# A change to a kernel

A Trainium2 kernel in Tile. Each change is traced through the code before it is run; then its result is given, and at the end why.

## The reference

~~~python
import numpy as np
import jax
import jax.numpy as jnp
def _softmax(x, axis=-1):
    return jax.nn.softmax(x, axis=axis)
def _gelu(x):
    return jax.nn.gelu(x, approximate=True)
def _silu(x):
    return jax.nn.silu(x)
def _sigmoid(x):
    return jax.nn.sigmoid(x)
def _layernorm(x, axis=-1, eps=1e-05):
    m = jnp.mean(x, axis=axis, keepdims=True)
    v = jnp.var(x, axis=axis, keepdims=True)
    return (x - m) / jnp.sqrt(v + eps)
def _scatter_add(tgt, idx, src, axis=0):
    return tgt.at[idx].add(src)
def _segment_sum(src, seg, n):
    return jax.ops.segment_sum(src, seg, n)
kernel_name = 'mk_seq_preln_d1_jaxref_r4_021d00'
def setup_inputs(seed: int=0):
    np.random.seed(seed)
    _w = jnp.asarray
    def _L0_attn_setup():
        import jax, jax.numpy as jnp
        import numpy as np
        B, L, D, H = (2, 512, 256, 16)
        C = D // H
        SCALE = 1.0 / np.sqrt(D).astype(np.float32)
        key = jax.random.key(seed)
        ks = jax.random.split(key, 5)
        return {'x': jax.random.normal(ks[0], (B, L, D), dtype=jnp.float32), 'w_qkv': jax.random.normal(ks[1], (3 * D, D), dtype=jnp.float32) * (1.0 / np.sqrt(D)), 'b_qkv': jax.random.normal(ks[2], (3 * D,), dtype=jnp.float32) * 0.02, 'w_o': jax.random.normal(ks[3], (D, D), dtype=jnp.float32) * (1.0 / np.sqrt(D)), 'b_o': jax.random.normal(ks[4], (D,), dtype=jnp.float32) * 0.02}
    _L0_attn_in = _L0_attn_setup()
    def _L0_ffn_setup():
        import jax, jax.numpy as jnp
        import numpy as np
        E = 8
        G = 4
        LG = 2
        TOPK = 2
        ROUTE_SCALE = 1.0
        def _grouped_mm(x, w, counts):
            counts = counts.astype(jnp.int32)
            if hasattr(jax.lax, 'ragged_dot'):
                return jax.lax.ragged_dot(x, w, counts)
            offs = jnp.cumsum(counts)
            eid = jnp.searchsorted(offs, jnp.arange(x.shape[0]), side='right')
            oh = jax.nn.one_hot(eid, w.shape[0], dtype=x.dtype)
            return jnp.einsum('nd,ne,edh->nh', x, oh, w)
        key = jax.random.key(seed)
        ks = jax.random.split(key, 8)
        bs, slen, dim, hid, shid = (2, 512, 256, 128, 256)
        std = 0.02
        return {'x': jax.random.normal(ks[0], (bs, slen, dim), jnp.float32), 'w_gate': jax.random.normal(ks[1], (E, dim), jnp.float32) * std, 'w1': jax.random.normal(ks[2], (E, dim, hid), jnp.float32) * std, 'w2': jax.random.normal(ks[3], (E, hid, dim), jnp.float32) * std, 'w3': jax.random.normal(ks[4], (E, dim, hid), jnp.float32) * std, 'sw1': jax.random.normal(ks[5], (shid, dim), jnp.float32) * std, 'sw2': jax.random.normal(ks[6], (dim, shid), jnp.float32) * std, 'sw3': jax.random.normal(ks[7], (shid, dim), jnp.float32) * std, 'expert_bias': jnp.zeros((E,), jnp.float32)}
    _L0_ffn_in = _L0_ffn_setup()
    _d = {'L0_attn_x': _L0_attn_in['x'], 'L0_attn_w_qkv': _L0_attn_in['w_qkv'], 'L0_attn_b_qkv': _L0_attn_in['b_qkv'], 'L0_attn_w_o': _L0_attn_in['w_o'], 'L0_attn_b_o': _L0_attn_in['b_o'], 'L0_ffn_w_gate': _L0_ffn_in['w_gate'], 'L0_ffn_w1': _L0_ffn_in['w1'], 'L0_ffn_w2': _L0_ffn_in['w2'], 'L0_ffn_w3': _L0_ffn_in['w3'], 'L0_ffn_sw1': _L0_ffn_in['sw1'], 'L0_ffn_sw2': _L0_ffn_in['sw2'], 'L0_ffn_sw3': _L0_ffn_in['sw3'], 'L0_ffn_expert_bias': _L0_ffn_in['expert_bias']}
    _x0 = _d['L0_attn_x']
    _d['L0_attn_x'] = jax.random.normal(jax.random.fold_in(jax.random.key(seed), 1), (4, 2048, 256), dtype=_x0.dtype)
    del _x0
    return _d
def reference(L0_attn_x, L0_attn_w_qkv, L0_attn_b_qkv, L0_attn_w_o, L0_attn_b_o, L0_ffn_w_gate, L0_ffn_w1, L0_ffn_w2, L0_ffn_w3, L0_ffn_sw1, L0_ffn_sw2, L0_ffn_sw3, L0_ffn_expert_bias):
    def _L0_attn_ref(x, w_qkv, b_qkv, w_o, b_o):
        import jax, jax.numpy as jnp
        import numpy as np
        B, L, D, H = (2, 512, 256, 16)
        C = D // H
        SCALE = 1.0 / np.sqrt(D).astype(np.float32)
        b, l, d = x.shape
        h, c = (H, d // H)
        qkv = jnp.einsum('bld,ed->ble', x, w_qkv) + b_qkv
        q, k, v = jnp.split(qkv, 3, axis=-1)
        q = q.reshape(b, l, h, c)
        k = k.reshape(b, l, h, c)
        v = v.reshape(b, l, h, c)
        attn = jax.nn.softmax(jnp.einsum('blhc,bmhc->bhlm', q, k) * SCALE, axis=-1)
        heads = jnp.einsum('bhlm,bmhc->blhc', attn, v).reshape(b, l, d)
        return jnp.einsum('bld,ed->ble', heads, w_o) + b_o + x
    def _L0_ffn_ref(x, w_gate, w1, w2, w3, sw1, sw2, sw3, expert_bias):
        import jax, jax.numpy as jnp
        import numpy as np
        E = 8
        G = 4
        LG = 2
        TOPK = 2
        ROUTE_SCALE = 1.0
        def _grouped_mm(x, w, counts):
            counts = counts.astype(jnp.int32)
            if hasattr(jax.lax, 'ragged_dot'):
                return jax.lax.ragged_dot(x, w, counts)
            offs = jnp.cumsum(counts)
            eid = jnp.searchsorted(offs, jnp.arange(x.shape[0]), side='right')
            oh = jax.nn.one_hot(eid, w.shape[0], dtype=x.dtype)
            return jnp.einsum('nd,ne,edh->nh', x, oh, w)
        bs, slen, dim = x.shape
        xf = x.reshape(-1, dim)
        N = xf.shape[0]
        logits = xf @ w_gate.T
        scores = jax.nn.softmax(logits.astype(jnp.float32), axis=-1)
        original = scores
        s = (scores + expert_bias).reshape(N, G, E // G)
        group_scores = jax.lax.top_k(s, 2)[0].sum(-1)
        top_groups = jax.lax.top_k(group_scores, LG)[1]
        keep = jnp.zeros((N, G), bool).at[jnp.arange(N)[:, None], top_groups].set(True)
        masked = jnp.where(keep[:, :, None], s, -jnp.inf).reshape(N, E)
        topk_idx = jax.lax.top_k(masked, TOPK)[1]
        weights = (jnp.take_along_axis(original, topk_idx, axis=1) * ROUTE_SCALE).astype(x.dtype)
        counts = jnp.bincount(topk_idx.reshape(-1), length=E)
        flat_idx = topk_idx.reshape(-1)
        routed_in = xf[flat_idx]
        routed_in = (routed_in.astype(jnp.float32) * weights.reshape(-1, 1)).astype(x.dtype)
        h = jax.nn.silu(_grouped_mm(routed_in, w1, counts)) * _grouped_mm(routed_in, w3, counts)
        routed_out = _grouped_mm(h, w2, counts)
        shared = jax.nn.silu(xf @ sw1.T) * (xf @ sw3.T) @ sw2.T
        out = shared.at[flat_idx].add(routed_out)
        return out.reshape(bs, slen, dim)
    x = L0_attn_x
    x = x + _L0_attn_ref(_layernorm(x, axis=-1), L0_attn_w_qkv, L0_attn_b_qkv, L0_attn_w_o, L0_attn_b_o)
    x = x + _L0_ffn_ref(_layernorm(x, axis=-1), L0_ffn_w_gate, L0_ffn_w1, L0_ffn_w2, L0_ffn_w3, L0_ffn_sw1, L0_ffn_sw2, L0_ffn_sw3, L0_ffn_expert_bias)
    return x
_drawn_inputs = setup_inputs
def setup_inputs(seed=0):
    import zlib
    import numpy as np
    out = dict(_drawn_inputs(seed))
    spreads = {'L0_ffn_expert_bias': (0.0, 0.8)}
    factors = {'L0_attn_w_qkv': 2.683,
     'L0_attn_b_qkv': 4.768,
     'L0_attn_b_o': 5.817,
     'L0_ffn_w_gate': 8.0,
     'L0_ffn_w1': 6.951,
     'L0_ffn_w2': 6.058,
     'L0_ffn_w3': 6.819,
     'L0_ffn_sw1': 6.758,
     'L0_ffn_sw2': 6.71,
     'L0_ffn_sw3': 6.699}
    for name, (base, spread) in spreads.items():
        noise = np.random.default_rng([zlib.crc32(name.encode()), seed]).standard_normal(out[name].shape)
        drawn = base * np.exp(spread * noise) if base else spread * noise
        out[name] = jnp.asarray(drawn.astype(out[name].dtype))
    for name, factor in factors.items():
        out[name] = (out[name] * factor).astype(out[name].dtype)
    return out
~~~

## The kernel

This version passes the check below.

~~~python
from contextlib import ExitStack
from collections import deque
import numpy as np
import concourse.bass as bass
import concourse.tile as tile
from concourse import mybir
F32 = mybir.dt.float32
F32R = mybir.dt.float32r
BF16 = mybir.dt.bfloat16
AF = mybir.ActivationFunctionType
ALU = mybir.AluOpType
AX = mybir.AxisListType
PSUM = bass.MemoryType.PSUM
DRAM = bass.MemoryType.DRAM
P = 128
D = 256
H = 16
C = 16
E = 8
HID = 128
QC = 512
TQ = QC // P
VW = 4 * (C + 1) + 15
EPS = 1e-5
SCALE = 1.0 / 16.0
BIG = 3e38
PACE = 0.55
CHAIN = 1
LWAIT = 1
PAT = ("S M1 X S M1 A M1 L X M1",)
def const_array(rows):
    cols, at, parts = {}, 0, []
    def put(name, a):
        nonlocal at
        a = np.broadcast_to(np.asarray(a, np.float32), (P, np.shape(a)[-1]))
        cols[name] = (at, at + a.shape[1])
        parts.append(a)
        at += a.shape[1]
    i = np.arange(P)
    put("ident", np.eye(P))
    put("ones", np.ones((P, P)))
    e = np.arange(E)
    put("tri8", (e[None, :] < e[:, None]).astype(np.float32).reshape(1, -1))
    g = np.arange(4)
    put("tri4", (g[None, :] < g[:, None]).astype(np.float32).reshape(1, -1))
    nt = rows // P
    put("rows", (2 * (np.arange(nt)[None, :, None] * P + i[:, None, None]) + np.arange(2)[None, None, :]).reshape(P, -1))
    return np.ascontiguousarray(np.concatenate(parts, 1)), cols
def pad_array(L):
    pad = np.zeros((32, L), np.float32)
    pad[15] = 1.0
    return pad
def body(tc, B, L, cols, x, wqkv, bqk, bv, wo, bo, wg, w1, w2, w3, sw1, sw2, sw3, ebias, cst, pad, out):
    nc = tc.nc
    V, S, G, T = nc.vector, nc.scalar, nc.gpsimd, nc.tensor
    nchunk = B * L // QC
    NT = B * L // P
    NK = L // P
    NKC = L // QC
    NPER = L // QC
    MXS = 2 * 4 * 2 * NKC // NK
    ctx = ExitStack()
    pool = lambda name, bufs=1, space=None: ctx.enter_context(
        tc.tile_pool(name=name, bufs=bufs, **({"space": space} if space else {})))
    cp = pool("const")
    sb = pool("sb")
    ps_st = pool("ps_st", 2, PSUM)
    ps_av = pool("ps_av", 1, PSUM)
    ps_m = pool("ps_m", 3, PSUM)
    dr = pool("dr", 1, DRAM)
    r2 = lambda a: a.rearrange("p a b -> p (a b)")
    def mtile(name):
        return ps_m.tile([P, 512], F32, tag="m", name=name)
    NOSYNC = mybir.DependencyInfo(mybir.DependencyClass.NoSync, mybir.DependencyReason.DATA)
    chain = [None]
    def core(ins):
        if CHAIN and chain[0] is not None:
            tc.add_manual_dep(ins.ins, chain[0], NOSYNC, reason="order")
        chain[0] = ins.ins.name
    def rows(t, c):
        return t[c * QC:(c + 1) * QC, :].rearrange("(t p) d -> p t d", p=P)
    def xtile(name):
        return sb.tile([P, TQ, D], F32, tag="x", name=name, bufs=3)
    def f4(name, dt=F32):
        return sb.tile([P, 2, QC], dt, tag="f4", name=name, bufs=3)
    def hl(name):
        return [sb.tile([P, 2, QC], F32R, tag="hl", name=f"{name}{q}", bufs=4) for q in "hl"]
    xin = {}
    def load_x(ch):
        xin[ch] = xtile(f"x_{ch}")
        nc.sync.dma_start(xin[ch], rows(x, ch))
    load_x(0)
    cs = cp.tile([P, cst.shape[1]], F32, tag="cs", name="cs")
    nc.scalar.dma_start(cs, cst)
    K = {n: cs[:, a:b] for n, (a, b) in cols.items()}
    ident = K["ident"]
    def weight(name, src, early=False):
        n = src.shape[1]
        tmp = sb.tile([P, 2, n], F32, tag="et" if early else "sth", name=f"wt_{name}", bufs=6 if early else 2)
        (nc.scalar if early else nc.sync).dma_start(tmp, src.rearrange("(t p) n -> p t n", p=P))
        h, l = [cp.tile([P, 2, n], F32R, tag=f"{name}{q}", name=f"{name}{q}") for q in "hl"]
        S.copy(r2(h), r2(tmp))
        V.tensor_tensor(r2(l), r2(tmp), r2(h).bitcast(F32), ALU.subtract)
        return h, l
    b_qk = cp.tile([P, 4], F32, tag="b_qk", name="b_qk")
    nc.scalar.dma_start(b_qk, bqk)
    w_k = weight("w_k", wqkv[:, 256:512], True)
    w_q = weight("w_q", wqkv[:, 0:256], True)
    w_v = weight("w_v", wqkv[:, 512:768], True)
    def small(name, src, shape):
        t = cp.tile(shape, F32, tag=name, name=name)
        nc.scalar.dma_start(t, src)
        return t
    def mm3(o, lhs, rhs, lsl, rsl):
        k = 0
        for t in range(2):
            for a, b in ((0, 0), (0, 1), (1, 0)):
                T.matmul(o, lhs[a][:, t, lsl], rhs[b][:, t, rsl], start=k == 0, stop=k == 5)
                k += 1
    kst = [cp.tile([P, L], F32R, tag=f"kst{i}", name=f"kst{i}") for i in range(4)]
    qst = [cp.tile([P, QC], F32R, tag=f"qst{i}", name=f"qst{i}") for i in range(6)]
    kd = [dr.tile([H, 64, L], F32, tag=f"kd{i}", name=f"kd{i}") for i in range(2)]
    qd = [dr.tile([H, 64, L], F32, tag=f"qd{i}", name=f"qd{i}") for i in range(2)]
    vd = [dr.tile([P, 4, NK, VW], F32, tag=f"vd{i}", name=f"vd{i}") for i in range(2)]
    ad = [dr.tile([H, 32, L], F32, tag=f"ad{i}", name=f"ad{i}") for i in range(2)]
    resd = dr.tile([B * L, D], F32, tag="resd", name="resd")
    nhalf = cp.tile([P, TQ], F32, tag="nhalf", name="nhalf")
    V.memset(nhalf, -0.5)
    def fill_rows(t, r0, h0, h1, tok=slice(0, L)):
        src = pad[r0:r0 + 16, tok]
        nc.sync.dma_start(t[h0:h1, 48:64, tok], src.unsqueeze(0).broadcast_to([h1 - h0, 16, src.shape[1]]))
    def layernorm(X, Y, name):
        st = sb.tile([P, TQ, 6], F32, tag="bnst", name=f"st_{name}", bufs=2)
        mv = sb.tile([P, TQ, 2], F32, tag="bnmv", name=f"mv_{name}", bufs=2)
        rs = sb.tile([P, 2, TQ], F32, tag="bnrs", name=f"rs_{name}", bufs=2)
        for i in range(TQ):
            V.bn_stats(st[:, i, :], X[:, i, :])
            V.bn_aggr(mv[:, i, :], st[:, i, :])
            yield
        V.tensor_scalar(rs[:, 0, :], mv[:, :, 1], EPS, None, ALU.add)
        G.tensor_tensor(rs[:, 0, :], rs[:, 0, :], nhalf, ALU.pow)
        yield
        V.scalar_tensor_tensor(rs[:, 1, :], mv[:, :, 0], -1.0, rs[:, 0, :], ALU.mult, ALU.mult)
        yield
        for i in range(TQ):
            S.activation(Y[:, i, :], X[:, i, :], AF.Identity, scale=rs[:, 0, i:i + 1], bias=rs[:, 1, i:i + 1])
            if i % 2:
                yield
    def to_channels(src, name, keep=None, alloc=None, fast=False):
        f = keep if keep is not None or fast else f4(f"f_{name}")
        h, l = hl(f"t_{name}")
        for c in range(2):
            pt = (alloc or mtile)(f"pt_{name}{c}")
            for i in range(TQ):
                T.transpose(pt[:, i * P:(i + 1) * P], src[:, i, c * P:(c + 1) * P], ident)
            if fast:
                S.copy(h[:, c, :], pt)
                V.tensor_tensor(l[:, c, :], pt, h[:, c, :].bitcast(F32), ALU.subtract)
                if keep is not None:
                    S.copy(f[:, c, :], pt)
            else:
                S.copy(f[:, c, :], pt)
                S.copy(h[:, c, :], f[:, c, :])
                G.tensor_tensor(l[:, c, :], f[:, c, :], h[:, c, :].bitcast(F32), ALU.subtract)
            yield
        return h, l
    mark = {}
    def wait(n):
        for _ in range(n):
            yield
    xTs = {}
    def qk_proj(b, c, m, alloc=None, fast=False):
        n = f"{b}_{c}_{m}"
        xT = xTs[b, c]
        w = w_k if m >= 2 else w_q
        tok = slice(c * QC, (c + 1) * QC)
        pp = (alloc or mtile)(f"pp_{n}")
        mm3(pp, w, xT, slice((m % 2) * P, (m % 2 + 1) * P), slice(0, QC))
        hi = sb.tile([P, QC], F32R, tag="hi", name=f"hi_{n}", bufs=2)
        lo = sb.tile([P, QC], F32R, tag="lo", name=f"lo_{n}", bufs=2)
        if fast:
            S.activation(hi, pp, AF.Identity, bias=b_qk[:, m:m + 1])
            V.scalar_tensor_tensor(lo, pp, b_qk[:, m:m + 1], hi.bitcast(F32), ALU.add, ALU.subtract)
        else:
            f = sb.tile([P, QC], F32, tag="qkf", name=f"qkf_{n}", bufs=2)
            S.activation(f, pp, AF.Identity, bias=b_qk[:, m:m + 1])
            S.copy(hi, f)
            mark["G"] = G.tensor_tensor(lo, f, hi.bitcast(F32), ALU.subtract).ins
        h0 = 8 * (m % 2)
        dst = (kd if m >= 2 else qd)[b % 2]
        for r, src in enumerate((hi, hi, lo) if m >= 2 else (hi, lo, hi)):
            nc.sync.dma_start(dst[h0:h0 + 8, 16 * r:16 * r + 16, tok], src.bitcast(F32))
    def v_proj(b, c, half, alloc=None):
        n = f"{b}_{c}_{half}"
        xT = xTs[b, c]
        pv = (alloc or mtile)(f"pv_{n}")
        for j in range(2):
            i = 2 * half + j
            mm3(pv[:, j * D:(j + 1) * D], xT, w_v, slice(i * P, (i + 1) * P), slice(0, D))
        vt = sb.tile([P, 4, 2, VW], F32, tag="vt", name=f"vt_{n}", bufs=2)
        G.memset(vt, 1.0)
        for j in range(2):
            S.copy(vt[:, :, j, 0:68].rearrange("p g (h c) -> p g h c", c=17)[:, :, :, 0:16],
                   pv[:, j * D:(j + 1) * D].rearrange("p (g h c) -> p g h c", g=4, c=16))
        k0 = c * TQ + 2 * half
        nc.sync.dma_start(vd[b % 2][:, :, k0:k0 + 2, :], vt)
    xls = {}
    def norm(b, c):
        n = f"{b}_{c}"
        xls[b, c] = sb.tile([P, TQ, D], F32, tag="xn", name=f"xl_{n}", bufs=2)
        yield from layernorm(xin[b * NPER + c], xls[b, c], f"a{n}")
    def turn(b, c, alloc=None, fast=False):
        xTs[b, c] = yield from to_channels(xls[b, c], f"x{b}_{c}", alloc=alloc, fast=fast)
    def residual(b, c):
        ch = b * NPER + c
        X, xl = xin.pop(ch), xls.pop((b, c))
        for i in range(TQ):
            G.tensor_tensor(X[:, i, :], X[:, i, :], xl[:, i, :], ALU.add)
            G.tensor_tensor(X[:, i, :], X[:, i, :], b_o, ALU.add)
            yield
        nc.sync.dma_start(rows(resd, ch), X)
    def qkv(b, c):
        load_x(b * NPER + c)
        yield
        yield from norm(b, c)
        yield from turn(b, c)
        yield
        for m in (2, 3, 0, 1):
            qk_proj(b, c, m)
            yield
        for half in range(2):
            v_proj(b, c, half)
            yield
        yield from residual(b, c)
        del xTs[b, c]
    oh = cp.tile([P, NT, 2, E], BF16, tag="oh", name="oh")
    wgt = cp.tile([P, NT, 2], F32, tag="wgt", name="wgt")
    def route(ch, x2T):
        n = f"{ch}"
        r = lambda nm, shape, dt=F32: sb.tile(shape, dt, tag="r_" + nm, name=f"{nm}_{n}", bufs=1)
        lgT = mtile(f"lgT_{n}")
        for t in range(2):
            for i in range(TQ):
                T.matmul(lgT[32 * i:32 * i + 32, 0:P], w_g[:, t, :], x2T[:, t, i * P:(i + 1) * P],
                         start=t == 0, stop=t == 1, tile_position=(0, 32 * i))
        lgs = r("lgs", [P, P])
        S.copy(lgs, lgT[:, 0:P])
        yield
        lg = mtile(f"lg_{n}")
        T.transpose(lg[:, 0:P], lgs, ident)
        l3 = lg[:, 0:P].rearrange("p (t e) -> p t e", e=32)[:, :, 0:E]
        b3 = lambda a, w=E: a.unsqueeze(2).broadcast_to([P, TQ, w])
        mx = r("mx", [P, TQ])
        V.tensor_reduce(mx, l3, AX.X, ALU.max)
        sc = r("sc", [P, TQ, E])
        V.tensor_tensor(sc, l3, b3(mx), ALU.subtract)
        S.activation(sc, sc, AF.Exp)
        yield
        sm = r("sm", [P, TQ])
        V.tensor_reduce(sm, sc, AX.X, ALU.add)
        V.reciprocal(sm, sm)
        V.tensor_tensor(sc, sc, b3(sm), ALU.mult)
        sel = r("sel", [P, TQ, E])
        V.tensor_tensor(sel, sc, e_b.unsqueeze(1).broadcast_to([P, TQ, E]), ALU.add)
        gs = r("gs", [P, TQ, 4])
        s4 = sel.rearrange("p t (g k) -> p t g k", k=2)
        V.tensor_tensor(gs, s4[:, :, :, 0], s4[:, :, :, 1], ALU.add)
        yield
        def rank(val, w, tri, nm):
            gt = r("gt" + nm, [P, TQ, w, w])
            eq = r("eq" + nm, [P, TQ, w, w])
            rk = r("rk" + nm, [P, TQ, w])
            a = val.unsqueeze(2).broadcast_to([P, TQ, w, w])
            o = val.unsqueeze(3).broadcast_to([P, TQ, w, w])
            V.tensor_tensor(gt, a, o, ALU.is_gt)
            V.tensor_tensor(eq, a, o, ALU.is_equal)
            V.tensor_tensor(eq, eq, tri.rearrange("p (a b) -> p a b", a=w).unsqueeze(1).broadcast_to([P, TQ, w, w]), ALU.mult)
            yield
            V.tensor_tensor(gt, gt, eq, ALU.add)
            V.tensor_reduce(rk, gt, AX.X, ALU.add)
            return rk
        rg = yield from rank(gs, 4, K["tri4"], "4")
        kp = r("kp", [P, TQ, 4])
        V.tensor_scalar(kp, rg, 1.5, None, ALU.is_lt)
        k8 = r("k8", [P, TQ, 4, 2])
        V.tensor_tensor(k8, s4, kp.unsqueeze(3).broadcast_to([P, TQ, 4, 2]), ALU.mult)
        kn = r("kn", [P, TQ, 4])
        V.tensor_scalar(kn, kp, -1.0, BIG, ALU.add, ALU.mult)
        V.tensor_tensor(k8, k8, kn.unsqueeze(3).broadcast_to([P, TQ, 4, 2]), ALU.add)
        yield
        rk = yield from rank(k8.rearrange("p t g k -> p t (g k)"), E, K["tri8"], "8")
        yield
        tsl = slice(ch * TQ, (ch + 1) * TQ)
        tm = r("tm", [P, TQ, 2, E])
        for j in range(2):
            V.tensor_scalar(oh[:, tsl, j, :], rk, float(j), None, ALU.is_equal)
        V.tensor_tensor(tm, oh[:, tsl], sc.unsqueeze(2).broadcast_to([P, TQ, 2, E]), ALU.mult)
        V.tensor_reduce(wgt[:, tsl, :], tm, AX.X, ALU.add)
        yield
    ah = cp.tile([P, 2, HID], F32R, tag="ah", name="ah")
    al = cp.tile([P, 2, HID], F32R, tag="al", name="al")
    abT = cp.tile([P, E, 8], F32, tag="abT", name="abT")
    acc8 = cp.tile([8, D], F32, tag="acc8", name="acc8")
    x8 = cp.tile([P, 2, 8], F32, tag="x8", name="x8")
    def tables():
        with tc.issue_after(mark["G"]):
            G.memset(ah.bitcast(F32), 0.0)
            G.memset(al.bitcast(F32), 0.0)
        aT = sb.tile([P, 2, E, 8], F32, tag="aT8", name="aT8", bufs=1)
        bT = sb.tile([P, E, 8], F32, tag="bT8", name="bT8", bufs=1)
        wes = {}
        def load(e):
            wes[e] = sb.tile([P, 2, 2, HID], F32, tag="sth", name=f"we_{e}", bufs=2)
            for q in range(2):
                nc.sync.dma_start(wes[e][:, q], (w1, w3)[q][e].rearrange("(t p) n -> p t n", p=P))
        load(0)
        for e in range(E):
            if e + 1 < E:
                load(e + 1)
            yield from wait(3)
            pa = mtile(f"ta{e}")
            for q in range(2):
                for t in range(2):
                    T.matmul(pa[:, 8 * q:8 * q + 8], wes[e][:, q, t, :], x8[:, t, :], start=t == 0, stop=t == 1)
            S.copy(aT[:, 0, e, :], pa[:, 0:8])
            S.copy(bT[:, e, :], pa[:, 8:16])
        yield
        G.tensor_copy(aT[:, 1], aT[:, 0])
        G.tensor_tensor(abT, bT, aT[:, 0], ALU.mult)
        yield from wait(2)
        pt = mtile("tb")
        T.transpose(pt[:, 0:P], aT.rearrange("p d e j -> p (d e j)"), ident)
        for d in range(2):
            r0 = 64 * d
            S.copy(ah[r0:r0 + 64, d, :], pt[r0:r0 + 64, 0:P])
            V.tensor_tensor(al[r0:r0 + 64, d, :], pt[r0:r0 + 64, 0:P], ah[r0:r0 + 64, d, :].bitcast(F32), ALU.subtract)
        yield
    def moe():
        r = lambda nm, shape, dt=F32: sb.tile(shape, dt, tag="m_" + nm, name=f"m_{nm}", bufs=1)
        big = lambda nm, shape: sb.tile(shape, F32, tag="x", name=f"m_{nm}", bufs=3)
        cs_ = r("cs", [P, E])
        V.tensor_reduce(cs_, oh.rearrange("p t s e -> p e (t s)"), AX.X, ALU.add)
        pc = mtile("m_pc")
        T.matmul(pc[:, 0:E], K["ones"], cs_, start=True, stop=True)
        st = r("st", [P, 2, E + 1])
        G.memset(st, 0.0)
        V.tensor_copy(st[:, 0, 1:E + 1], pc[:, 0:E])
        cur = 0
        for d in (1, 2, 4):
            o, c = st[:, 1 - cur], st[:, cur]
            V.tensor_copy(o[:, 0:d + 1], c[:, 0:d + 1])
            V.tensor_tensor(o[:, d + 1:], c[:, d + 1:], c[:, 1:E + 1 - d], ALU.add)
            cur = 1 - cur
        cum = st[:, cur]
        NR = 2 * NT
        of = oh.rearrange("p t s e -> p (t s) e")
        wf = wgt.rearrange("p t s -> p (t s)")
        wsq = r("wsq", [P, NR])
        G.tensor_tensor(wsq, wf, wf, ALU.mult)
        oj = big("oj", [P, NR, E])
        G.tensor_tensor(oj, of, wsq.unsqueeze(2).broadcast_to([P, NR, E]), ALU.mult)
        ge = sb.tile([P, NR, E + 1], F32, tag="vst", name="m_ge", bufs=2)
        V.tensor_tensor(ge, K["rows"].unsqueeze(2).broadcast_to([P, NR, E + 1]),
                        cum.unsqueeze(1).broadcast_to([P, NR, E + 1]), ALU.is_ge)
        oe = big("oe", [P, NR, E])
        V.tensor_tensor(oe, ge[:, :, 0:E], ge[:, :, 1:E + 1], ALU.subtract)
        w_2 = [sb.tile([P, 4, D], F32, tag="x1", name=f"m_w2{h}", bufs=2) for h in range(2)]
        for h in range(2):
            nc.sync.dma_start(w_2[h], w2[4 * h:4 * h + 4].rearrange("e p n -> p e n"))
        yield
        pg = ps_av.tile([P, QC], F32, tag="av", name="pg")
        GR = 8
        NG = NR // GR
        ows, oTs, ths = {}, {}, {}
        def pick(g):
            sl = slice(g * GR, (g + 1) * GR)
            ob = sb.tile([P, GR, E, 8], BF16, tag="vt", name=f"ob_{g}", bufs=2)
            ow = ows[g] = sb.tile([P, GR, E, 8], F32, tag=("qkf", "lo")[g % 2], name=f"ow_{g}", bufs=2)
            ee = oe[:, sl, :].unsqueeze(3).broadcast_to([P, GR, E, 8])
            V.tensor_tensor(ob, ee, of[:, sl, :].unsqueeze(2).broadcast_to([P, GR, E, 8]), ALU.mult)
            G.tensor_tensor(ow, ee, oj[:, sl, :].unsqueeze(2).broadcast_to([P, GR, E, 8]), ALU.mult)
            pt = mtile(f"mo_{g}")
            obf = ob.rearrange("p r e j -> p (r e j)")
            for q in range(GR // 2):
                T.matmul(pt[:, q * P:(q + 1) * P], obf[:, q * P:(q + 1) * P], identb, start=True, stop=True)
            oT = oTs[g] = sb.tile([P, GR // 2, P], F32R, tag="hi", name=f"oT_{g}", bufs=2)
            V.tensor_copy(r2(oT), pt)
        def hidden(g):
            oT = oTs.pop(g)
            pu = ps_st.tile([P, 2, QC], F32, tag="st", name=f"mu_{g}")
            for q in range(4):
                for h, a in enumerate((ah, al)):
                    T.matmul(pu[:, q // 2, (q % 2) * 256:(q % 2 + 1) * 256], oT[:, q, :], r2(a), start=h == 0, stop=h == 1)
            th = ths[g] = sb.tile([P, GR, HID], F32, tag="et", name=f"mth_{g}", bufs=6)
            r0 = g * GR
            for q in range(4):
                S.activation(th[:, q, :], pu[:, 0, q * HID:(q + 1) * HID], AF.Sigmoid, scale=wf[:, r0 + q:r0 + q + 1])
            V.tensor_tensor(th[:, 4:8, :], pu[:, 1, :].rearrange("p (q h) -> p q h", q=4),
                            wf[:, r0 + 4:r0 + 8].unsqueeze(2).broadcast_to([P, 4, HID]), ALU.mult)
            S.activation(r2(th[:, 4:8, :]), r2(th[:, 4:8, :]), AF.Sigmoid)
        def gather(g):
            th, ow = ths.pop(g), ows.pop(g)
            for q in range(GR):
                ri = g * GR + q
                T.matmul(pg[:, 0:64], th[:, q, :], ow[:, q].rearrange("p e j -> p (e j)"),
                         start=ri == 0, stop=ri == NR - 1)
        for g in range(NG + 2):
            if g < NG:
                pick(g)
            if 1 <= g <= NG:
                hidden(g - 1)
            if g >= 2:
                gather(g - 2)
            yield
        gb = r("gb", [P, E, 8])
        V.tensor_tensor(gb, pg[:, 0:64].rearrange("p (e j) -> p e j", e=E), abT, ALU.mult)
        pr = mtile("m_pr")
        for e in range(E):
            T.matmul(pr[0:8, 0:D], gb[:, e, :], w_2[e // 4][:, e % 4, :], start=e == 0, stop=e == E - 1)
        V.tensor_tensor(acc8, pr[0:8, 0:D], acc8, ALU.add)
        nc.sync.dma_start(out[0:8, :], acc8)
        yield
    def heads_in(b, c, nh, aT, ahl, eng, lag):
        n = f"{b}_{c}"
        w = H * QC // P
        s1 = sb.tile([P, w], F32, tag="s1", name=f"s1_{n}", bufs=1)[0:nh * QC // w, :]
        tok = slice(c * QC, (c + 1) * QC)
        nc.sync.dma_start(s1, ad[b % 2][0:nh, 16, tok].rearrange("h (a n) -> h a n", n=w))
        parts = [(t, min(P, 16 * nh - P * t)) for t in range(2) if 16 * nh > P * t]
        for t, np_ in parts:
            nc.sync.dma_start(aT[0:np_, t, :], ad[b % 2][8 * t:8 * t + np_ // 16, 0:16, tok])
        yield from wait(1 + lag)
        V.reciprocal(s1, s1)
        rd = dr.tile([H * QC], F32, tag="rd", name=f"rd_{n}", bufs=2)
        nc.sync.dma_start(rd[0:nh * QC].rearrange("(p n) -> p n", n=w), s1)
        rb = f4(f"rb_{n}")
        for t, np_ in parts:
            nc.sync.dma_start(rb[0:np_, t, :], rd[8 * t * QC:(8 * t + np_ // 16) * QC].rearrange("(h q) -> h q", q=QC)
                              .unsqueeze(1).broadcast_to([np_ // 16, 16, QC]))
        yield from wait(3 + lag)
        for t, np_ in parts:
            eng.tensor_tensor(aT[0:np_, t, :], aT[0:np_, t, :], rb[0:np_, t, :], ALU.mult)
            S.copy(ahl[0][0:np_, t, :], aT[0:np_, t, :])
            eng.tensor_tensor(ahl[1][0:np_, t, :], aT[0:np_, t, :], ahl[0][0:np_, t, :].bitcast(F32), ALU.subtract)
    def post_a(b, c, ahl=None):
        ch = b * NPER + c
        n = f"{b}_{c}"
        fast = ahl is not None
        R = xtile(f"res_{n}")
        nc.sync.dma_start(R, rows(resd, ch))
        if not fast:
            ahl = hl(f"at_{n}")
            yield from heads_in(b, c, H, f4(f"aT_{n}"), ahl, G, 3 if b == B - 1 else 0)
            yield from wait(2)
        x1 = sb.tile([P, TQ, D], F32, tag="x1", name=f"x1_{n}", bufs=2)
        for half in range(2):
            po = mtile(f"po_{n}_{half}")
            for j in range(2):
                i = 2 * half + j
                mm3(po[:, j * D:(j + 1) * D], ahl, W["w_o"], slice(i * P, (i + 1) * P), slice(0, D))
            V.tensor_tensor(r2(x1[:, 2 * half:2 * half + 2, :]), po, r2(R[:, 2 * half:2 * half + 2, :]), ALU.add)
            yield
        x2 = sb.tile([P, TQ, D], F32, tag="xn", name=f"x2_{n}", bufs=2)
        yield from layernorm(x1, x2, f"b{n}")
        x2T = f4(f"x2T_{n}")
        x2hl = yield from to_channels(x2, f"x2{n}", keep=x2T, fast=fast)
        return ch, n, x1, x2T, x2hl
    last = {}
    def post_first(b, c):
        n = f"{b}_{c}l"
        last["ahl"] = hl(f"at_{n}")
        yield from heads_in(b, c, H - 4, f4(f"aT_{n}"), last["ahl"], G, 3)
    def last_heads(ao):
        pt = mtile("lh0")
        for i in range(TQ):
            T.transpose(pt[:, i * P:(i + 1) * P], ao[:, i * P:(i + 1) * P], ident)
        p4 = pt.rearrange("p (t h w) -> p t h w", t=TQ, w=32)
        rc = sb.tile([P, TQ, 4], F32, tag="rc", name="rc", bufs=1)
        at = sb.tile([P, TQ, P], F32, tag="qkf", name="lh_at", bufs=2)
        G.memset(at, 0.0)
        V.reciprocal(rc, p4[:, :, :, 16])
        V.tensor_tensor(at[:, :, 64:].rearrange("p t (h c) -> p t h c", c=16), p4[:, :, :, 0:16],
                        rc.unsqueeze(3).broadcast_to([P, TQ, 4, 16]), ALU.mult)
        pt = mtile("lh1")
        for i in range(TQ):
            T.transpose(pt[:, i * P:(i + 1) * P], at[:, i, :], ident)
        h, l = last["ahl"]
        S.copy(h[64:, 1, :], pt[64:, :])
        V.tensor_tensor(l[64:, 1, :], pt[64:, :], h[64:, 1, :].bitcast(F32), ALU.subtract)
    def post_b(ch, n, x1, x2T, x2hl, rt, eng=G):
        hT = f4(f"hT_{n}")
        hhl = hl(f"hT_{n}")
        for m in range(2):
            pa = mtile(f"pa_{n}_{m}")
            mm3(pa, W["s_1"], x2hl, slice(m * P, (m + 1) * P), slice(0, QC))
            th = sb.tile([P, QC], F32, tag="sth", name=f"th_{n}_{m}", bufs=2)
            S.activation(th, pa, AF.Tanh, scale=0.5)
            if eng is G:
                yield
            V.scalar_tensor_tensor(th, th, 1.0, pa, ALU.add, ALU.mult)
            yield
            next(rt, None)
            yield
            pb = mtile(f"pb_{n}_{m}")
            mm3(pb, W["s_3"], x2hl, slice(m * P, (m + 1) * P), slice(0, QC))
            V.scalar_tensor_tensor(hT[:, m, :], pb, 0.5, th, ALU.mult, ALU.mult)
            S.copy(hhl[0][:, m, :], hT[:, m, :])
            eng.tensor_tensor(hhl[1][:, m, :], hT[:, m, :], hhl[0][:, m, :].bitcast(F32), ALU.subtract)
            yield
            next(rt, None)
            yield
        yield
        for half in range(2):
            pd = mtile(f"pd_{n}_{half}")
            for j in range(2):
                i = 2 * half + j
                mm3(pd[:, j * D:(j + 1) * D], hhl, W["s_2"], slice(i * P, (i + 1) * P), slice(0, D))
            xv = r2(x1[:, 2 * half:2 * half + 2, :])
            V.tensor_tensor(xv, pd, xv, ALU.add)
            yield
        if ch == 0:
            S.copy(acc8, x1[0:8, 0, :])
            nc.sync.dma_start(out[8:P, :], x1[8:P, 0, :])
            nc.sync.dma_start(out[P:QC, :].rearrange("(t p) d -> p t d", p=P), x1[:, 1:, :])
        else:
            nc.sync.dma_start(rows(out, ch), x1)
    def both(a, b):
        live = [a, b]
        while live:
            for g in list(live):
                try:
                    next(g)
                except StopIteration:
                    live.remove(g)
            yield
    def post(b, c):
        end = b * NPER + c == nchunk - 1
        p = yield from post_a(b, c, last.get("ahl") if end else None)
        ch, x2T = p[0], p[3]
        rt = route(ch, x2T)
        next(rt)
        if ch == 0:
            G.tensor_copy(x8, x2T[:, :, 0:8])
            if B == 1:
                queue.append(tables())
        if not end:
            yield
            yield from post_b(*p, rt)
            yield from rt
        else:
            for _ in rt:
                pass
            yield from both(moe(), post_b(*p, iter(()), V))
    queue = deque()
    def pump(k=1):
        while k > 0 and queue:
            try:
                next(queue[0])
                k -= 1
            except StopIteration:
                queue.popleft()
    def drain(gen=None):
        while queue and (gen is None or gen in queue):
            pump()
    units = [(b, g, c) for b in range(B - 1) for g in range(4) for c in range(NPER)]
    units += [(B - 1, g, c) for h in range(2) for g in range(4) for c in range(h * NPER // 2, (h + 1) * NPER // 2)]
    fresh = [u == 0 or units[u][:2] != units[u - 1][:2] for u in range(len(units))]
    kset = np.cumsum(fresh) - 1
    vst = {}
    def kq(u, p):
        return kst[2 * int(kset[u] % 2) + p], qst[2 * (u % 3) + p]
    def load_k(u, cols):
        b, g, c = units[u]
        for p in range(2):
            h = 4 * g + 2 * p
            nc.sync.dma_start(kq(u, p)[0][:, cols].bitcast(F32), kd[b % 2][h:h + 2, :, cols].rearrange("h r n -> (h r) n"))
    def load_unit(u, keys=True):
        b, g, c = units[u]
        for p in range(2):
            h = 4 * g + 2 * p
            nc.sync.dma_start(kq(u, p)[1].bitcast(F32),
                              qd[b % 2][h:h + 2, :, c * QC:(c + 1) * QC].rearrange("h r n -> (h r) n"))
        if keys and fresh[u]:
            load_k(u, slice(0, L))
    def load_v(u):
        b, g, c = units[u]
        if fresh[u]:
            vst[kset[u]] = sb.tile([P, NK, VW], F32, tag="vst", name=f"vst_{kset[u]}", bufs=2)
            mark["D"] = nc.sync.dma_start(vst[kset[u]], vd[b % 2][:, g]).ins
    later = deque()
    qz = []
    def mx_stream():
        for u in range(len(units)):
            ms = sb.tile([P, 4, TQ, NKC], F32, tag="ms", name=f"ms_{u}", bufs=2)
            for kc in range(NKC):
                for p in range(2):
                    kt_, qt_ = kq(u, p)
                    for qt in range(TQ):
                        for j in range(2):
                            pm = mtile(f"mx_{u}_{kc}{p}{qt}{j}")
                            r0 = 64 * j
                            keys = slice(kc * QC, (kc + 1) * QC)
                            if u == 0:
                                T.matmul(pm, qz[p][:, j, qt * P:(qt + 1) * P], kt_[:, keys], start=True, stop=True)
                            else:
                                core(T.matmul(pm, qt_[r0:r0 + 63, qt * P:(qt + 1) * P], kt_[r0:r0 + 63, keys],
                                              start=True, stop=True))
                            mark["V"] = V.tensor_reduce(ms[:, 2 * p + j, qt, kc:kc + 1], pm, AX.X, ALU.max).ins
                            if (p, qt, kc, j) == (1, TQ - 1, NKC - 1, 1):
                                finish_mx(u, ms)
                            yield
    def finish_mx(u, ms):
        mm = sb.tile([P, 4 * TQ], F32, tag="mm", name=f"mm_{u}", bufs=2)
        V.tensor_reduce(mm, ms.rearrange("p h q k -> p (h q) k"), AX.X, ALU.max)
        def tr():
            pt = mtile(f"mt_{u}")
            ins = T.transpose(pt[0:4 * TQ, 0:P], mm, ident).ins
            mr = sb.tile([4 * TQ, P], F32R, tag="mr", name=f"mr_{u}", bufs=2)
            S.activation(mr, pt[0:4 * TQ, 0:P], AF.Copy, scale=-1.0)
            for p in range(2):
                qt_ = kq(u, p)[1]
                for j in range(2):
                    r0, h = 64 * j + 63, 2 * p + j
                    nc.sync.dma_start(qt_[r0:r0 + 1, :].bitcast(F32).rearrange("o (a n) -> o a n", n=P),
                                      mr[TQ * h:TQ * h + TQ, :].bitcast(F32))
            return ins
        later.append((LWAIT, tr))
    def finish_unit(u, av):
        b, g, c = units[u]
        if u == len(units) - 1:
            ao = sb.tile([P, QC], F32, tag="ao", name=f"ao_{u}", bufs=2)
            S.copy(ao, av)
            last_heads(ao)
            return
        ao = sb.tile([P, QC], F32, tag="ao", name=f"ao_{u}", bufs=2)
        S.copy(ao, av)
        nc.sync.dma_start(ad[b % 2][4 * g:4 * g + 4, :, c * QC:(c + 1) * QC].rearrange("h r n -> (h r) n"), ao)
    pair = []
    def alloc(name):
        if not pair:
            t = ps_st.tile([P, 2, QC], F32, tag="st", name=name)
            pair.extend((t[:, 1, :], t[:, 0, :]))
        return pair.pop()
    def run(gen):
        for _ in gen:
            pass
    def front(c, alloc=alloc):
        run(turn(0, c, alloc, fast=c < 2))
        qk_proj(0, c, 2, alloc, fast=c == 0)
        load_k(0, slice(c * QC, (c + 1) * QC))
    def proj(c, *ms):
        for m in ms:
            qk_proj(0, c, m, alloc)
    def v_pair(c):
        for half in range(2):
            v_proj(0, c, half, alloc)
    def maxima(n):
        for _ in range(n):
            next(mxs)
    load_x(1)
    fill_rows(kd[0], 0, 0, 4)
    fill_rows(qd[0], 16, 0, 4, slice(0, QC))
    load_x(2)
    for i in range(2):
        qz.append(sb.tile([P, 2, QC], F32R, tag="et", name=f"qz{i}", bufs=6))
        V.memset(r2(qz[i]).bitcast(F32), 0.0)
    mxs = mx_stream()
    run(norm(0, 0))
    run(norm(0, 1))
    front(0, mtile)
    qk_proj(0, 0, 0, mtile, fast=True)
    load_unit(0, keys=False)
    for p in range(2):
        for j in range(2):
            r0 = 64 * j
            S.copy(qz[p][r0:r0 + 48, j, :], qst[p][r0:r0 + 48, :].bitcast(F32))
    b_o = small("b_o", bo.partition_broadcast(P), [P, D])
    bvc = small("bvc", bv, [P, 2])
    wob = sb.tile([P, 2, QC], F32, tag="et", name="wob", bufs=6)
    nc.scalar.dma_start(wob[:, :, 0:D], wo.rearrange("(t p) n -> p t n", p=P))
    G.tensor_copy(wob[:, :, D:D + P], bvc.unsqueeze(2).broadcast_to([P, 2, P]))
    pb0 = mtile("bo")
    for t in range(2):
        T.matmul(pb0[:, :D], wob[:, t, D:D + P], wob[:, t, 0:D], start=t == 0, stop=t == 1)
    V.tensor_tensor(b_o, pb0[:, :D], b_o, ALU.add)
    norm2 = norm(0, 2)
    for _ in range(5):
        next(norm2)
    front(1)
    run(residual(0, 0))
    load_x(3)
    run(norm2)
    proj(0, 3, 1)
    v_pair(0)
    maxima(16)
    front(2)
    proj(1, 0, 1)
    fill_rows(qd[0], 16, 0, 4, slice(QC, L))
    load_unit(1)
    proj(1, 3)
    v_pair(1)
    run(residual(0, 1))
    run(norm(0, 3))
    maxima(16)
    front(3)
    v_pair(2)
    run(residual(0, 2))
    maxima(16)
    v_pair(3)
    run(residual(0, 3))
    load_v(0)
    proj(2, 0, 1, 3)
    maxima(16)
    mt = later.popleft()[1]()
    with tc.issue_after(mt):
        proj(3, 0, 1, 3)
    for c in range(4):
        del xTs[0, c]
    def setup():
        yield
        for i in range(2):
            h = 0 if i else 4
            with tc.issue_after(mark["D"]):
                fill_rows(kd[i], 0, h, H)
                fill_rows(qd[i], 16, h, H)
            yield
        with tc.issue_after(mark["G"]):
            G.memset(w_g, 0.0)
            G.tensor_copy(identb, ident)
        nc.sync.dma_start(w_g[:, :, 0:E], wg.rearrange("(t p) n -> p t n", p=P))
        nc.sync.dma_start(e_b, ebias.partition_broadcast(P))
        for n, src in (("w_o", wo), ("s_1", sw1), ("s_3", sw3), ("s_2", sw2)):
            with tc.issue_after(mark["S"]), tc.issue_after(mark["V"]):
                W[n] = weight(n, src)
            yield
    W = {}
    w_g = cp.tile([P, 2, 32], F32, tag="w_g", name="w_g")
    e_b = cp.tile([P, E], F32, tag="e_b", name="e_b")
    identb = cp.tile([P, P], BF16, tag="identb", name="identb")
    LEAD = max(1, NK // 4)
    for _ in range(LEAD * MXS):
        next(mxs, None)
    chain[0] = None
    ready = []
    av = None
    def do_av():
        nonlocal av
        while ready:
            u, kt, es = ready.pop(0)
            if kt == 0:
                av = ps_av.tile([P, QC], F32, tag="av", name=f"av_{u}")
            b, g, c = units[u]
            for q in range(4):
                core(T.matmul(av[32 * q:32 * q + 32, :], vst[kset[u]][:, kt, 17 * q:17 * q + 32], es[q // 2][:, q % 2, :],
                              start=kt == 0, stop=kt == NK - 1, tile_position=(0, 32 * q)))
            if kt == NK - 1:
                finish_unit(u, av)
                if b == B - 1 and g == 3 and u < len(units) - 1:
                    queue.append(post(b, c))
                if u == len(units) - 2:
                    queue.append(post_first(B - 1, NPER - 1))
    nqkv = {}
    credit = [0.0]
    queue.append(setup())
    for u, (b, g, c) in enumerate(units):
        if u % 4 == 0:
            w = u % (4 * NPER) // 4
            if b + 1 < B and w < NPER:
                nqkv[b + 1] = qkv(b + 1, w)
                queue.append(nqkv[b + 1])
            if b and w < NPER:
                queue.append(post(b - 1, w))
            if B > 1 and b == B - 1 and w == 0:
                queue.append(tables())
        for kt in range(NK):
            es = []
            for op in PAT[kt % len(PAT)].split():
                if op == "S":
                    p = len(es)
                    kt_, qt_ = kq(u, p)
                    st = ps_st.tile([P, 2, QC], F32, tag="st", name=f"st_{u}_{kt}_{p}")
                    for j in range(2):
                        r0 = 64 * j
                        core(T.matmul(st[:, j, :], kt_[r0:r0 + 64, kt * P:(kt + 1) * P], qt_[r0:r0 + 64, :], start=True, stop=True))
                    et = sb.tile([P, 2, QC], F32, tag="et", name=f"et_{u}_{kt}_{p}", bufs=6)
                    mark["S"] = S.activation(et, st, AF.Exp, scale=SCALE).ins
                    es.append(et)
                elif op[0] == "M":
                    for _ in range(int(op[1:]) * MXS // 4):
                        next(mxs, None)
                elif op == "A":
                    do_av()
                elif op == "L":
                    for _ in range(len(later)):
                        left, run = later.popleft()
                        if left <= 0:
                            run()
                        else:
                            later.append((left - 1, run))
                elif op == "X":
                    credit[0] += 2.0 if u >= len(units) - 2 else PACE
                    while credit[0] >= 1:
                        credit[0] -= 1
                        pump(1)
            ready.append((u, kt, es))
            if kt == NK - LEAD - 1 and u + 2 < len(units):
                if units[u + 2][0] != units[u][0] and units[u + 2][0] in nqkv:
                    drain(nqkv[units[u + 2][0]])
                load_unit(u + 2)
            if kt == NK // 2 and u + 1 < len(units):
                load_v(u + 1)
    drain()
    do_av()
    while later:
        later.popleft()[1]()
    queue.append(post(B - 1, NPER - 1))
    drain()
    ctx.close()
def _layout(inputs, B, L):
    f = lambda n: np.ascontiguousarray(inputs[n])
    cst, cols = const_array(B * L)
    a = {
        "x": f("L0_attn_x").reshape(B * L, D),
        "wqkv": f("L0_attn_w_qkv").T,
        "bqk": f("L0_attn_b_qkv")[:512].reshape(4, P).T,
        "bv": f("L0_attn_b_qkv")[512:].reshape(2, P).T,
        "wo": f("L0_attn_w_o").T,
        "bo": f("L0_attn_b_o"),
        "wg": f("L0_ffn_w_gate").T,
        "w1": f("L0_ffn_w1"),
        "w2": f("L0_ffn_w2"),
        "w3": f("L0_ffn_w3"),
        "sw1": f("L0_ffn_sw1").T,
        "sw2": f("L0_ffn_sw2").T,
        "sw3": f("L0_ffn_sw3").T,
        "ebias": f("L0_ffn_expert_bias"),
        "cst": cst,
        "pad": pad_array(L),
    }
    return {k: np.ascontiguousarray(v) for k, v in a.items()}, cols
def kernel(**inputs):
    import concourse.bacc as bacc
    from concourse.bass_utils import run_bass_kernel_spmd
    inputs = {k: np.asarray(v) for k, v in inputs.items()}
    B, L, _ = inputs["L0_attn_x"].shape
    a, cols = _layout(inputs, B, L)
    nc = bacc.Bacc("TRN2", target_bir_lowering=False, num_devices=1)
    args = {n: nc.dram_tensor(n, v.shape, mybir.dt.from_np(v.dtype), kind="ExternalInput").ap() for n, v in a.items()}
    out = nc.dram_tensor("out", (B * L, D), F32, kind="ExternalOutput").ap()
    with tile.TileContext(nc) as tc:
        body(tc, B, L, cols, out=out, **args)
    r = run_bass_kernel_spmd(nc, [a], core_ids=[0])
    return r.results[0]["out"].reshape(B, L, D)
~~~

## The check

Each version is built for the chip and then run in the instruction-level simulator with its race detector on. The run must end, and the outputs must be finite and agree with the reference within bounds. A version can fail by a data race, a semaphore race, a deadlock, NaN or inf, wrong values, a read of memory that it has not written, or a refusal by the build. The simulator fills memory that was never written with NaN and refuses most reads of bytes that still belong to an earlier tile. Tile gives a tile its slot at its first write; tiles of one tag take their slots in the order in which the code first writes them, while other ready work may be reordered; a deadlock over slots is found when the kernel is built.

## Change 1, to the kernel above

~~~diff
--- before.py
+++ after.py
@@ -50,7 +50,7 @@
     pad = np.zeros((32, L), np.float32)
     pad[15] = 1.0
     return pad
-def body(tc, B, L, cols, x, wqkv, bqk, bv, wo, bo, wg, w1, w2, w3, sw1, sw2, sw3, ebias, cst, pad, out):
+def body(tc, B, L, cols, x, wqkv, bqk, bst, bv, wo, bo, wg, w1, w2, w3, sw1, sw2, sw3, ebias, cst, pad, out):
     nc = tc.nc
     V, S, G, T = nc.vector, nc.scalar, nc.gpsimd, nc.tensor
     nchunk = B * L // QC
@@ -106,6 +106,8 @@
     nc.scalar.dma_start(b_qk, bqk)
     w_k = weight("w_k", wqkv[:, 256:512], True)
     w_q = weight("w_q", wqkv[:, 0:256], True)
+    b_st = cp.tile([P, 6], F32, tag="b_st", name="b_st")
+    nc.scalar.dma_start(b_st, bst)
     w_v = weight("w_v", wqkv[:, 512:768], True)
     def small(name, src, shape):
         t = cp.tile(shape, F32, tag=name, name=name)
@@ -644,10 +646,27 @@
     def run(gen):
         for _ in gen:
             pass
+    def spread(w, name):
+        t = sb.tile([P, 2, 2, 4, 64], F32R, tag="et", name=name, bufs=6)
+        V.memset(t.rearrange("p q t h r -> p (q t h r)").bitcast(F32), 0.0)
+        for q in range(2):
+            for k in range(2):
+                S.copy(t[:, q, k, :, 0:48].rearrange("p h (r i) -> p h r i", i=16),
+                       w[q][:, k, 0:64].rearrange("p (h i) -> p h i", i=16).unsqueeze(2).broadcast_to([P, 4, 3, 16]))
+        return [t[:, q].rearrange("p t h r -> p t (h r)") for q in range(2)]
+    def stack(c, q, p, alloc, dst):
+        n = f"{q}{c}{p}"
+        ps = alloc(f"sk_{n}")
+        mm3(ps, first[q], xTs[0, c], slice(p * P, (p + 1) * P), slice(0, QC))
+        f = sb.tile([P, QC], F32, tag="qkf", name=f"sf_{n}", bufs=2)
+        hi = sb.tile([P, QC], F32R, tag="hi", name=f"sh_{n}", bufs=2)
+        S.activation(f, ps, AF.Identity, bias=b_st[:, 2 * q + p:2 * q + p + 1])
+        S.copy(hi, f)
+        V.scalar_tensor_tensor(dst, hi.bitcast(F32), b_st[:, 4 + q:5 + q], f, ALU.mult, ALU.add)
     def front(c, alloc=alloc):
         run(turn(0, c, alloc, fast=c < 2))
-        qk_proj(0, c, 2, alloc, fast=c == 0)
-        load_k(0, slice(c * QC, (c + 1) * QC))
+        for p in range(2):
+            stack(c, 0, p, alloc, kst[p][:, c * QC:(c + 1) * QC])
     def proj(c, *ms):
         for m in ms:
             qk_proj(0, c, m, alloc)
@@ -658,22 +677,20 @@
         for _ in range(n):
             next(mxs)
     load_x(1)
-    fill_rows(kd[0], 0, 0, 4)
-    fill_rows(qd[0], 16, 0, 4, slice(0, QC))
     load_x(2)
     for i in range(2):
         qz.append(sb.tile([P, 2, QC], F32R, tag="et", name=f"qz{i}", bufs=6))
-        V.memset(r2(qz[i]).bitcast(F32), 0.0)
+        G.memset(r2(qz[i]).bitcast(F32), 0.0)
     mxs = mx_stream()
+    first = [spread(w_k, "first_k"), spread(w_q, "first_q")]
     run(norm(0, 0))
     run(norm(0, 1))
     front(0, mtile)
-    qk_proj(0, 0, 0, mtile, fast=True)
-    load_unit(0, keys=False)
     for p in range(2):
+        stack(0, 1, p, alloc, qst[p])
         for j in range(2):
-            r0 = 64 * j
-            S.copy(qz[p][r0:r0 + 48, j, :], qst[p][r0:r0 + 48, :].bitcast(F32))
+            r = slice(64 * j, 64 * j + 64)
+            (G.tensor_copy if j else S.copy)(qz[p][r, j, :], qst[p][r, :].bitcast(F32))
     b_o = small("b_o", bo.partition_broadcast(P), [P, D])
     bvc = small("bvc", bv, [P, 2])
     wob = sb.tile([P, 2, QC], F32, tag="et", name="wob", bufs=6)
@@ -690,18 +707,18 @@
     run(residual(0, 0))
     load_x(3)
     run(norm2)
-    proj(0, 3, 1)
     v_pair(0)
     maxima(16)
+    proj(0, 0, 1, 2, 3)
     front(2)
-    proj(1, 0, 1)
-    fill_rows(qd[0], 16, 0, 4, slice(QC, L))
+    fill_rows(qd[0], 16, 0, 4)
+    proj(1, 0)
     load_unit(1)
-    proj(1, 3)
     v_pair(1)
     run(residual(0, 1))
     run(norm(0, 3))
     maxima(16)
+    proj(1, 1, 2, 3)
     front(3)
     v_pair(2)
     run(residual(0, 2))
@@ -709,20 +726,22 @@
     v_pair(3)
     run(residual(0, 3))
     load_v(0)
-    proj(2, 0, 1, 3)
     maxima(16)
     mt = later.popleft()[1]()
     with tc.issue_after(mt):
-        proj(3, 0, 1, 3)
-    for c in range(4):
-        del xTs[0, c]
+        proj(2, 0, 2)
+    def rest():
+        for c, m in ((3, 0), (3, 2), (2, 1), (3, 1), (2, 3), (3, 3)):
+            qk_proj(0, c, m)
+            yield
+        for c in range(4):
+            del xTs[0, c]
     def setup():
         yield
         for i in range(2):
-            h = 0 if i else 4
             with tc.issue_after(mark["D"]):
-                fill_rows(kd[i], 0, h, H)
-                fill_rows(qd[i], 16, h, H)
+                fill_rows(kd[i], 0, 0, H)
+                fill_rows(qd[i], 16, 0 if i else 4, H)
             yield
         with tc.issue_after(mark["G"]):
             G.memset(w_g, 0.0)
@@ -761,6 +780,7 @@
                     queue.append(post_first(B - 1, NPER - 1))
     nqkv = {}
     credit = [0.0]
+    queue.append(rest())
     queue.append(setup())
     for u, (b, g, c) in enumerate(units):
         if u % 4 == 0:
@@ -816,6 +836,13 @@
     queue.append(post(B - 1, NPER - 1))
     drain()
     ctx.close()
+def stack_bias(b):
+    t = np.zeros((2, 2, 2, 4, 16), np.float32)
+    for q, b0 in enumerate((256, 0)):
+        t[q, :, :, 0:3] = b[b0:b0 + 64].reshape(2, 2, 1, 16)
+    t[0, :, :, 3, 15] = 1.0
+    r = np.arange(P) % 64 // 16
+    return np.concatenate([t.reshape(4, P).T] + [-(r == k)[:, None].astype(np.float32) for k in (2, 1)], 1)
 def _layout(inputs, B, L):
     f = lambda n: np.ascontiguousarray(inputs[n])
     cst, cols = const_array(B * L)
@@ -836,6 +863,7 @@
         "ebias": f("L0_ffn_expert_bias"),
         "cst": cst,
         "pad": pad_array(L),
+        "bst": stack_bias(f("L0_attn_b_qkv")),
     }
     return {k: np.ascontiguousarray(v) for k, v in a.items()}, cols
 def kernel(**inputs):
~~~

### Trace

1. The diff, hunk by hunk.
   - `body` gains the input `bst`.
   - `b_st` is a new [P, 6] F32 constant, loaded on the scalar queue.
   - New `spread` makes tiles of tag `et` ([P,2,2,4,64] F32R). New `stack` uses tags `qkf` and `hi` and writes `kst`/`qst` directly. `front` now calls `stack` instead of `qk_proj(…, 2)` plus `load_k`.
   - Start-up: two `fill_rows` go; `qz` is zeroed on G; `first` holds two spread tiles; unit 0's queries come from `stack`; the `qz` copies cover 64 rows, half of them on G.
   - The `proj` calls are reordered, and the full `fill_rows(qd[0], 16, 0, 4)` comes before `load_unit(1)`.
   - Generator `rest` holds the last six projections and the `del`; `setup` fills all heads of `kd[0]`; `rest` is queued before `setup`.
   - `stack_bias` and the entry `"bst"` are new.

2. `stack_bias` layout. `t` is (q, p, j, r, i), so `t.reshape(4, P).T` has column 2q+p and row 64j+16r+i. `b0` is 256 for q=0 (keys) and 0 for q=1 (queries), which matches `first = [spread(w_k…), spread(w_q…)]`. `b[b0:b0+64].reshape(2, 2, 1, 16)` broadcasts into (2,2,3,16). Attribute calls bind before unary minus, so the masks are float −1 or −0. The shape [128, 6] equals `b_st`, and `body` receives `bst` by keyword.

3. `spread` by numbers. For one (q, k), the output `t[:, q, k, :, 0:48]` has free dims h (step 64), r (16), i (1). The input has h (16), r (0), i (1), so both have partitions plus three dims. The source `w[q][:, k, 0:64]` covers heads 0–3. The view `p t (h r)` is [P, 2, 256], and slice p*128 holds heads 2p and 2p+1. Rows 48–63 of each head are zero weights, written by `V.memset` on the whole tile beforehand. Is every byte written before the matmul? Yes: 1024 elements by the memset, then the copies over part of them, ordered by Tile.
   The copy reads an F32R tile without `.bitcast(F32)`, whereas the other elementwise readers cast. It is a 4-byte SBUF operand at an aligned address on ScalarE, whose results here already go to F32R tiles. No printed line refuses it, but it stays a small residual risk.

4. `stack` values. `mm3` gives W·x in fp32, then `f` = that plus the bias, and `hi` is `f` rounded. `dst` = hi·mask + f. For keys, column 4 is −1 on r=2, giving rows (hi, hi, lo), the former `(hi, hi, lo)`. For queries, column 5 is −1 on r=1, giving (hi, lo, hi), the former order. Elsewhere −0·hi + f = f, rounded at the F32R write. Row 63 of keys: 0 + 1.0 = 1, as `pad[15] = 1.0` gave it. Row 63 of queries: 0, as `pad[16:32]` gave it. Rows 48–62: 0.
   Legality: the V instruction has two SBUF inputs and an SBUF scalar, all starting at partition 0, so the different-quadrant hazard that the Trainium skill describes under VectorE does not arise. PSUM is read only by S.

5. Destinations. `kq(0, p)` is `kst[p], qst[p]`, because kset[0]=0. `front(c)` writes `kst[p][:, c*QC:(c+1)*QC]` for c=0..3, so all 2048 columns are written. Unit 0's maxima take 16 per kc: after front(0) and front(1) come kc=0, after front(2) kc=1, after front(3) kc=2, then kc=3. Each read follows its write.

6. `qz`. For j=0, S copies rows 0–63; for j=1, G copies rows 64–127 into `qz[p][64:128, 1, :]`. Both are SBUF, so GpSimd may touch them. The values are already rounded. Row 63 could have picked up the negative maximum, but `tr` writes it only after all 64 maxima, later in code order, so the copy sees 0. The opposite half stays zero from `G.memset`.

7. Slots of `et` (6). Order: wt_w_k, wt_w_q, wt_w_v, qz0, qz1, first_k; then first_q takes wt_w_k's slot, whose readers are the early copy and subtraction. `wob` takes wt_w_q's, released likewise. No release depends on a later first write.

8. Slots of `hl` (4, two per xT). front(2) takes xT of c=0: its last readers are `v_pair(0)` and `proj(0, 0, 1, 2, 3)`, both written before. front(3) takes c=1's: `proj(1, 0)`, `v_pair(1)` and `proj(1, 1, 2, 3)` all come before. Now `rest` reads c=2 and c=3 inside the loop. Does another `hl` allocation precede it? The next is `turn` in `qkv(1, 0)`, which is queued at u=0 after `rest` and `setup`, and `pump` serves only `queue[0]`. That suspicion closes on `queue.append(rest())`.

9. Units' reads of DRAM, in time.
   - Unit 1: `load_unit(1)` follows `proj(1, 0)` (rows 0–47, heads 0–7) and the fill (rows 48–63, all tokens).
   - Unit 2: loaded at u=0, kt=11, since NK−LEAD−1 = 11; `proj(2, 0, 2)` was traced before the loop.
   - Unit 3: loaded at u=1, kt=11. PACE 0.55 gives 8 pumps over unit 0; the first runs (3,0).
   - Unit 4: loaded at u=2, kt=11, fresh, reading `kd[0]` heads 4–7 for all tokens. m=2 ran for c=0,1,2, and (3,2) is pump 2. Rows 48–63: pumps 1–6 finish `rest`, pump 7 is the first yield of `setup`, pump 8 fills `kd[0]` and `qd[0]`, within unit 0.
   - Unit 8 needs m=1 and m=3: pumps 3–6.
   - Batch 2 reuses `kd[0]` heads 0–3; their pad rows are filled by `fill_rows(kd[i], 0, 0, H)`.
   
   No DRAM byte is read unwritten.

10. Marks and names. `mark["D"]` is set by `load_v(0)`, and `mark["G"]` by the non-fast `qk_proj`. `mark["S"]` and `mark["V"]` exist before `setup` reaches the weights. `front` uses `run` as the helper; its rebinding `left, run = …` comes only in the loop, after the last `front`. `del xTs[0, c]` runs when `rest` is exhausted, once.

11. PSUM. Calls of `alloc`: front(1) 4, v 2, proj 4, front(2) 4, proj 1, v 2, proj 3, front(3) 4, v 2, v 2, proj 2 = 30, an even count, each half one bank. `rest` uses `mtile`, 3 buffers, with consumers on S directly after the matmuls, so no cycle with the `core` chain appears.

12. Space, in bytes per partition. Constants: cs 1856, early weights 12288, kst 32768, qst 12288, late weights 16384, the rest about 7570, near 83154. `sb`: x 12288, f4 12288, hl 16384, et 24576, sth 4096, hi/lo/qkf 12288, vt 5312, xn 8192, route 4128, vst 10624, x1 8192, ao 4096, others about 3944, near 126408. The total is about 209562 against about 212,800; `b_st` adds 24 (32 if padded), so it fits. The other new tiles reuse tags of equal size.

13. Weighing. The layouts, the hi/lo pattern, row 63 and the slot order all agree with what the units read. The riskiest new access is `rest` reading xT of c=2 and c=3 inside the loop; `queue.append(rest())` before any `qkv` closes it. The F32R source of the `spread` copy leaves a minor doubt about a refusal. The forecast is a pass.

Verdict before the run: it passes the check (chance of passing: 88 in 100).

### Result

The version passed the check.

## Why change 1 passed

A near version produced NaN or inf:

~~~text
NonfiniteError: kd0_108 has 65536 nan elements, 25%
~~~

From that version to this one:

~~~diff
--- before.py
+++ after.py
@@ -740,8 +740,7 @@
         yield
         for i in range(2):
-            h = 0 if i else 4
             with tc.issue_after(mark["D"]):
-                fill_rows(kd[i], 0, h, H)
-                fill_rows(qd[i], 16, h, H)
+                fill_rows(kd[i], 0, 0, H)
+                fill_rows(qd[i], 16, 0 if i else 4, H)
             yield
         with tc.issue_after(mark["G"]):
~~~

The place most open to breakage is the pad rows 48 to 63 of `kd[0]`, heads 0 to 3. The change removes the early `fill_rows(kd[0], 0, 0, 4)`, because unit 0 now gets its keys from `stack`, straight into `kst`. Batch 0 therefore never loads those heads from DRAM. Batch 2 does: `kd[b % 2]` is `kd[0]` again, and `load_k` for group 0 reads all 64 rows of heads 0 to 3. `qk_proj` writes only rows 0 to 47, so the pad rows rest on `fill_rows(kd[i], 0, 0, H)` in `setup`.

The near version kept `h = 0 if i else 4`, so it filled heads 4 to 15 of `kd[0]` only. Its message fits exactly. One `load_k` transfer takes 2 heads x 64 rows x 2048 tokens = 262144 elements. The unfilled part is 2 x 16 x 2048 = 65536, which is 25%. The message does not name the unit; batch 2, group 0 is the likely one.

In the kernel before the change the same `h` was safe because the early fill covered heads 0 to 3. `qd[0]` may still start at 4, since `fill_rows(qd[0], 16, 0, 4)` remains.

The deciding rule, that memory never written holds NaN, comes from the stated check; which rows lack a writer comes from the code.

On a chip. No chip run of this version is shown, and a pass in the simulator leaves that open.

The trace in hindsight. Step 9 decided it: "Batch 2 reuses `kd[0]` heads 0–3; their pad rows are filled by `fill_rows(kd[i], 0, 0, H)`" names exactly the line that the near version lacked. Two counts in the trace are false, though neither changes a conclusion. Step 9 gives 8 pumps over unit 0, but `PAT` has two `X` entries, so 16 key tiles add 32 x 0.55 = 17.6 credits, which is 17 pumps; pump 8, which fills `kd[0]`, still falls within unit 0. Step 11 gives 30 calls of `alloc`, but it leaves out the two of `stack(0, 1, p, alloc, qst[p])`; the count is 32, which is still even. The 126408 bytes for `sb` recompute. Step 3 left open whether the uncast F32R source of the `spread` copy would be refused; the pass shows that the build accepts it. The riskiest access named in step 13, `rest` reading its xT tiles late, is sound by queue order, but the near version failed at the pad rows instead.

To carry over. When an early fill of a reused DRAM buffer is removed because its first reader now bypasses the buffer, find the later batch that reads the same rows and the remaining write that covers every head.
